# A change to a kernel

A Trainium2 kernel in raw Bass. Each change is traced through the code before it is run; then its result is given, and at the end why.

## The inputs

From the reference program:

~~~python
kernel_name = 'mk_gnn_resnorm_d4_gnn_r16_f038f3'
~~~

The reference program's inputs, by name, type and shape:

~~~text
x: float32 [6250, 32]
src: int32 [200000]
dst: int32 [200000]
edge_attr_32: float32 [200000, 32]
edge_weight: float32 [200000]
L1_gnn_lin0_w: float32 [32, 32]
L1_gnn_lin0_b: float32 [32]
L1_gnn_en1_w: float32 [128, 32]
L1_gnn_en1_b: float32 [128]
L1_gnn_en2_w: float32 [1024, 128]
L1_gnn_en2_b: float32 [1024]
L1_gnn_conv_bias: float32 [32]
L1_gnn_gru_wih: float32 [96, 32]
L1_gnn_gru_whh: float32 [96, 32]
L1_gnn_gru_bih: float32 [96]
L1_gnn_gru_bhh: float32 [96]
L2_gnn_weight: float32 [32, 32]
L2_gnn_bias: float32 [32]
~~~

## The kernel

This version passes the check below. Parts that the changes do not touch are left out, as marked.

~~~python
from contextlib import ExitStack, contextmanager
import concourse.bass as bass
from concourse import mybir
from concourse.alu_op_type import AluOpType as ALU
F32 = mybir.dt.float32
BF16 = mybir.dt.bfloat16
F16 = mybir.dt.float16
I32 = mybir.dt.int32
U32 = mybir.dt.uint32
ACT = mybir.ActivationFunctionType
AX = mybir.AxisListType.X
P = 128
NODES, D, EDGES, K = 6250, 32, 200000, 128
EQ, ET = 125, 1600
NQ, NM = 98, 64
WN = 8
NC = NM // WN
NB, PW = 4, 16
HI, LO = 49, 16
NW = HI * LO
TC, L, BODIES = 16, 4, 38
TP = L * TC * BODIES
TS = TC // 2
JC, JBODIES = 8, 49
JT = L * JC * JBODIES
RING = 64
AT = TS + 1
EC, BATCHES = 8, L * BODIES
OQ, OC = 128, 19
PAD = TP - (EDGES - 1) // P - NW
GATE = 4 * D
META = 5
ROW = META + D
STEPS0, STEPS1, ALPHA, EPS = 3, 6, 0.9, 1e-5
# ... lines 35 to 40 stand in the diff
@contextmanager
def phase(nc, *names):
    with ExitStack() as ctx:
        sems = [ctx.enter_context(nc.semaphore(n)) for n in names]
        with nc.Block() as block:
            yield (block, *sems)
        nc.gpsimd.dma_reset()
        for s in sems:
            nc.gpsimd.sem_clear(s)
        nc.all_engine_barrier()
class Chain:
    def __init__(self, eng, sem, base=0):
        self.eng, self.sem, self.base, self.n = eng, sem, base, 0
    def __call__(self, ins):
        self.n += 1
        ins.then_inc(self.sem, 1)
        self.eng.wait_ge(self.sem, self.base + self.n)
def peeled(eng, count, ahead=1, behind=0):
    yield from range(ahead)
    with eng.Fori(ahead, count - behind) as i:
        yield i
    yield from range(count - behind, count)
def is_first(i):
    return isinstance(i, int) and i == 0
def is_last(i, count):
    return isinstance(i, int) and i == count - 1
def wait_after_first(eng, sem, value):
    if not is_first(value):
        eng.wait_ge(sem, value)
def hold(eng, sem):
    eng.sem_inc(sem, 1)
class Mem:
    pass
def load_nodes(sp, dst, dram, sem):
    sp.dma_start(dst[0:FULL, :], dram[0:FULL * NM, :].rearrange("(q m) f -> q (m f)", m=NM)).then_inc(sem, 16)
    sp.dma_start(dst[FULL:FULL + 1, 0:REST * D],
                 dram[FULL * NM:NODES, :].rearrange("(q m) f -> q (m f)", q=1)).then_inc(sem, 16)
# ... lines 78 to 80 left out
        def _(sp):
            sp.dma_start(m.src[:, :], src.rearrange("(q t) -> q t", t=ET)).then_inc(edges_in, 16)
            sp.dma_start(m.dst[:, :], dst.rearrange("(q t) -> q t", t=ET)).then_inc(edges_in, 16)
            sp.dma_start(m.wcol[:, :], weight.rearrange("(q t) -> q t", t=ET)).then_inc(edges_in, 16)
            sp.wait_ge(edges_in, 48)
        @block.gpsimd
        def _(pool):
            nc.gpsimd.iota(m.iota_i[:, :], [[1, NW]], base=0, channel_multiplier=0).then_inc(iotas, 1)
            nc.gpsimd.iota(m.pcol_i[:, :], [[1, 1]], base=0, channel_multiplier=1).then_inc(iotas, 1)
# ... lines 90 to 170 left out
        def _(act):
            for k in range(8):
                act.wait_ge(turned, k + 1)
                nc.scalar.activation(m.rows_t[:, k, :], m.ps_g[0:RT, k % 4, 0:4 * EQ], ACT.Copy).then_inc(copied, 1)
# ... lines 175 to 251 left out
        attr_in, scattered, win_in = (attr_a, attr_b), (scat_a, scat_b), (win_a, win_b)
# ... lines 253 to 369 left out
        def _(act):
            with act.Fori(0, SBODIES) as i:
                for h in range(2):
                    act.wait_ge(added, i * 2 + h + 1)
                    nc.scalar.activation(m.start_sb[h], m.ps_start, ACT.Copy).then_inc(started, 1)
# ... lines 375 to 378 left out
        rows_in, (meta_kept, masked, degs, deg_sb), deg_out, held_sp = sems[0:4], sems[4:8], sems[8:12], sems[12]
# ... lines 380 to 433 left out
def close_up_sources(nc, m):
    with phase(nc, "numbers", "counted", "turned", "turned_sb", "placed", "summed", "moved", "reached", "totalled",
# ... lines 436 to 438 left out
        def _(sp):
            sp.wait_ge(rounded, 3)
            sp.dma_start(m.need_dram.unsqueeze(0), m.need_i[:, :]).then_inc(kept, 16)
            sp.wait_ge(kept, 16)
            sp.dma_start(m.need_at[:, :], m.need_dram.rearrange("(i k) -> i k", k=L)).then_inc(kept, 16)
            sp.wait_ge(kept, 32)
        @block.gpsimd
        def _(pool):
            nc.gpsimd.iota(m.rows_i[:, :], [[1, JT]], base=0, channel_multiplier=0).then_inc(numbers, 1)
# ... lines 448 to 473 left out
        def _(pe):
# ... lines 475 to 480 left out
            for ch in range(OC):
                mm = nc.tensor.matmul(m.ps_need, m.ones[:, :], m.reached[:, ch, :], start=(ch == 0), stop=(ch == OC - 1))
            mm.then_inc(totalled, 1)
            turn_chunk(0)
            for ch in range(OC):
# ... lines 486 to 489 left out
                for b in range(4):
                    mm = nc.tensor.matmul(m.ps_g[:, b, 0:JT // 4], m.src_turned[ch % 2],
# ... lines 492 to 495 left out
        def _(act):
            for ch in range(OC):
                act.wait_ge(turned, ch + 1)
                if ch >= 2:
                    act.wait_ge(summed, ch - 1)
                nc.scalar.activation(m.src_turned[ch % 2], m.ps_s2[ch % 2][0:OQ, 0:P], ACT.Copy).then_inc(turned_sb, 1)
def owner_of(own, c):
    return own.rearrange("t (q c) -> t c q", c=NC)[:, c, :]
def own_tiles(nc, m, dve, own, named, used):
    for ch in range(OC):
        if ch >= 2:
            dve.wait_ge(used, ch - 1)
        nc.vector.tensor_scalar(own[ch % 2], m.iota[0:OQ, :], m.win_of[:, ch:ch + 1], None, ALU.is_equal).then_inc(named, 1)
def node_degrees(nc, m):
    with phase(nc, "deg_in", "named", "summed", "copied", "rooted", "own") as (
            block, deg_in, named, summed, copied, rooted, own):
        @block.sync
        def _(sp):
            for j in range(3):
                sp.dma_start(m.deg_t[:, :, j * WN:(j + 1) * WN],
                             m.deg_dram[j, :].rearrange("(ch t n) -> t ch n", t=OQ, n=WN)).then_inc(deg_in, 16)
        @block.tensor
        def _(pe):
            pe.wait_ge(deg_in, 48)
            for ch in range(OC):
                pe.wait_ge(named, ch + 1)
                for c in range(NC):
                    mm = nc.tensor.matmul(m.ps_degree[:, c * 3 * WN:(c + 1) * 3 * WN], owner_of(m.own_e[ch % 2], c),
                                          m.deg_t[:, ch, :], start=(ch == 0 and c == 0), stop=(ch == OC - 1),
                                          skip_group_check=True)
                mm.then_inc(summed, 1)
        @block.vector
        def _(dve):
# ... lines 529 to 531 left out
            dve.wait_ge(summed, OC)
            psd = m.ps_degree.rearrange("q (c j n) -> q c j n", c=NC, j=3)
            per = lambda x: x.rearrange("q (c n) -> q c n", c=NC)
            do(V.tensor_copy(per(m.deg_w), psd[:, :, 0, :]))
            do(V.tensor_scalar(m.positive, m.deg_w, 0.0, 2.0 ** 15, ALU.is_gt, ALU.mult))
            do(V.tensor_scalar_max(m.deg_w, m.deg_w, 1e-38))
# ... lines 538 to 543 stand in the diff
                do(V.reciprocal(x, x))
            do(V.tensor_tensor(m.inv_w, m.deg_w, m.positive, ALU.mult))
        @block.scalar
        def _(act):
            act.wait_ge(copied, 1)
# ... lines 549 to 554 stand in the diff
    _, places = nc.values_load_multi_w_load_instructions(
        table, engines=[engine], min_val=0, max_val=(RING - 1) * D,
        skip_runtime_bounds_check_because="place_windows keeps every place within the ring and every block below JT // JC")
    return places
def gather_rows(nc, m, pool, got, landed, room, held):
    for b in range(JT // JC):
        if b >= RING // JC:
            pool.wait_ge(room, b - RING // JC + 1)
            hold(pool, held)
        elif b >= L:
            pool.wait_ge(landed, b - L + 1)
            hold(pool, held)
        for t in range(JC):
            row = b * JC + t
            nc.gpsimd.indirect_dma_start(
                m.xg_ring[:, row % RING * D:(row % RING + 1) * D], None, m.node_dram,
                bass.IndirectOffsetOnAxis(ap=m.src_c[:, row:row + 1], axis=0)).then_inc(got[b % L], 16)
def count_blocks(nc, m, sp, got, landed, copied, room):
    for i in peeled(sp, JBODIES):
        if not is_first(i):
            table = bass.at_runtime_partition(m.need_at[0:1, 0:L], i - 1)
            _, need = nc.values_load_multi_w_load_instructions(
                table, engines=[mybir.EngineType.SP], min_val=0, max_val=2 * L * BODIES - 1,
                skip_runtime_bounds_check_because="close_up_sources keeps every number between 0 and that of the last half batch")
        for j in range(L):
            sp.wait_ge(got[j], i * 16 * JC + 16 * JC)
            sp.sem_inc(landed, 1)
            if not is_first(i):
                sp.wait_ge(copied, (need[j] & 511) + 1)
                sp.sem_inc(room, 1)
def conv_pass(nc, m, after):
    U = TC // 2
    with phase(nc, "got_a", "got_b", "got_c", "got_d", "eh_a", "eh_b", "st_a", "st_b", "st_c", "st_d", "landed", "room",
               "copied", "masked", "twinned", "made", "summed", "g_done", "g_sb", "s_sb", "grouped", "pj_sb", "folded",
               "out_sb", "held_dve", "held_pool") as (block, *sems):
        got, eh_in, stored = sems[0:4], sems[4:6], sems[6:10]
        (landed, room, copied, masked, twinned, made, summed, g_done, g_sb, s_sb, grouped, pj_sb, folded, out_sb,
         held_dve, held_pool) = sems[10:26]
        def skewed(eng, *steps, tail=None, behind=0):
# ... lines 594 to 608 left out
        def _(pool):
            gather_rows(nc, m, pool, got, landed, room, held_pool)
        @block.sync
        def _(sp):
            count_blocks(nc, m, sp, got, landed, copied, room)
        @block.vector
        def _(dve):
            V = nc.vector
            dve.sem_inc(made, 2 * L)
            def meta(n, word):
                return m.meta_t[:, bass.ds(n * TC * 3, TC * 3)].rearrange("s (t r) -> s t r", r=3)[:, :, word]
            def prepare(i, n, h):
# ... lines 621 to 628 left out
                for q in range(2):
                    places = ring_rows(nc, m, mybir.EngineType.DVE, i, h, q)
# ... lines 631 to 709 left out
            def copy_sums(i, n, h):
                act.wait_ge(summed, n + 1 + L)
                act.wait_ge(folded, n + 1)
                for j in range(4):
                    rows = slice(D * j, D * (j + 1))
                    nc.scalar.activation(m.s_diag[h][rows, :, j, :],
                                         m.ps_s[rows, :, j, :], copy).then_inc(s_sb, 1)
# ... lines 717 to 744 left out
def plain_pass(nc, m, weight, after, encode=None):
    per = 2 if weight is not None else 1
    with phase(nc, "got_a", "got_b", "got_c", "got_d", "st_a", "st_b", "st_c", "st_d", "landed", "room", "copied", "masked",
               "summed", "s_sb", "folded", "out_sb", "held_act", "held_pool", "attr_a", "attr_b", "eh_a", "eh_b", "unpacked",
               "turned", "turned_sb", "encoded", "biased", "relu") as (block, *sems):
        got, stored, (landed, room, copied, masked, summed, s_sb, folded, out_sb, held_act, held_pool) = (
            sems[0:4], sems[4:8], sems[8:18])
        attr_in, eh_out, (unpacked, turned, turned_sb, encoded, biased, relu) = sems[18:20], sems[20:22], sems[22:28]
# ... lines 753 to 767 left out
        def _(pool):
            gather_rows(nc, m, pool, got, landed, room, held_pool)
        @block.sync
        def _(sp):
            count_blocks(nc, m, sp, got, landed, copied, room)
# ... lines 773 to 809 left out
        def _(dve):
# ... lines 811 to 813 left out
            def meta(n, word):
                return m.meta_t[:, bass.ds(n * TC * 3, TC * 3)].rearrange("s (t r) -> s t r", r=3)[:, :, word]
# ... lines 816 to 823 left out
            def copy_sums(i, n, h):
                dve.wait_ge(summed, n + 1 + L)
                dve.wait_ge(folded, n + 1)
                for j in range(4):
                    rows = slice(D * j, D * (j + 1))
                    V.tensor_copy(m.s_diag[h][rows, :, j, :],
                                  m.ps_s[rows, :, j, :]).then_inc(s_sb, 1)
            def copy_out(i, n, h):
                dve.wait_ge(folded, n + 1 + L)
                wait_after_first(dve, stored[h], i * 16)
                V.tensor_copy(m.part[h], m.ps_out).then_inc(out_sb, 1)
# ... lines 835 to 854 left out
            if encode is not None:
                dve.sem_inc(unpacked, 2)
                dve.sem_inc(turned_sb, 1)
                dve.sem_inc(biased, 2)
                dve.sem_inc(relu, 1)
# ... lines 860 to 863 left out
        def _(pe):
            mm = nc.tensor.matmul
            pe.sem_inc(summed, L)
            pe.sem_inc(folded, L)
            def sum_and_project(i, n, h):
                pe.wait_ge(copied, 2 * n + 2)
                pe.wait_ge(masked, n * per + per)
                pe.wait_ge(s_sb, n * 4 + 1)
# ... lines 872 to 874 left out
                s.then_inc(summed, 1)
                pe.wait_ge(s_sb, n * 4 + 5)
                pe.wait_ge(out_sb, n + 1)
                mm(m.ps_out, m.s[h], after, start=True, stop=True).then_inc(folded, 1)
            def turn_rows(i, n, h):
# ... lines 880 to 884 left out
                mt.then_inc(turned, 1)
# ... lines 886 to 889 left out
                    me = mm(m.ps_eh[h % 2][:, g, :], m.attr_t[h % 2][:, g * P:(g + 1) * P], m.en1[:, :], start=True, stop=True)
                me.then_inc(encoded, 1)
            if encode is not None:
                pe.sem_inc(turned, 2)
                pe.sem_inc(encoded, 2)
# ... lines 895 to 900 stand in the diff
        bounds = (0, 5, 10, 15, OC)
        @block.sync
        def _(sp):
            parts = m.part_dram.rearrange("(ch t n) o -> t ch (n o)", t=OQ, n=WN)
            for j in range(4):
                a, b = bounds[j], bounds[j + 1]
                sp.dma_start(m.parts[:, a:b, :], parts[:, a:b, :]).then_inc(parts_in[j], 16)
        @block.vector
        def _(dve):
            own_tiles(nc, m, dve, m.own_p, named, agg)
        @block.tensor
        def _(pe):
            for ch in range(OC):
# ... lines 914 to 916 left out
                for c in range(NC):
                    mm = nc.tensor.matmul(m.agg_of[c], owner_of(m.own_p[ch % 2], c), m.parts[:, ch, :],
                                          start=(ch == 0 and c % 2 == 0), stop=(ch == OC - 1),
                                          skip_group_check=True)
                mm.then_inc(agg, 1)
            pe.wait_ge(agg, OC)
def by_node(x, rows=NM):
    return x.unsqueeze(2).broadcast_to([NQ, rows, D])
def by_feature(x, rows=NM):
    return x[:, 0:D].unsqueeze(1).broadcast_to([NQ, rows, D])
def feats(x):
    return x.rearrange("q (m f) -> q m f", f=D)
def layer_norm(nc, m, do, to_act, from_act, x, y):
    V = nc.vector
# ... lines 931 to 948 left out
def load_everything(nc, m, x, w):
    with phase(nc, "cleared", "loaded") as (block, cleared, loaded):
        @block.vector
        def _(dve):
            do = Chain(dve, cleared)
            for t in (m.x, m.en1, m.lin0, m.gru_i, m.gru_h):
                do(nc.vector.memset(t, 0.0))
        @block.sync
        def _(sp):
# ... lines 958 to 963 left out
            def spread(x, rows, times):
# ... lines 965 to 974 left out
            for j in range(4):
                rows = slice(D * j, D * (j + 1))
# ... lines 977 to 986 left out
        def _(dve):
            do = Chain(dve, own)
            V = nc.vector
            do(V.tensor_tensor(m.gate_b[:, 0:2 * D], m.bias_i[:, 0:2 * D], m.bias_h[:, 0:2 * D], ALU.add))
            do(V.tensor_copy(m.gate_b[:, 2 * D:3 * D], m.bias_i[:, 2 * D:3 * D]))
            do(V.tensor_copy(m.gate_b[:, 3 * D:GATE], m.bias_h[:, 2 * D:3 * D]))
def propagate(nc, m):
    def scaled_state(src):
        with phase(nc, "ready", "stored", "own") as (block, ready, stored, own):
            @block.vector
            def _(dve):
                do = Chain(dve, own)
                do(nc.vector.tensor_tensor(feats(m.y), feats(src), by_node(m.inv_w), ALU.mult))
                dve.sem_inc(ready, 1)
            @block.sync
# ... lines 1002 to 1008 stand in the diff
            def _(dve):
                V = nc.vector
                do = Chain(dve, own)
                do(V.tensor_scalar_mul(m.y, m.x, 1.0 - ALPHA))
                for c in range(NB):
                    part = slice(c * PW * D, (c + 1) * PW * D)
# ... lines 1015 to 1018 left out
                do(V.tensor_tensor(feats(m.y), feats(m.h), by_node(m.inv_w), ALU.mult))
                dve.sem_inc(ready, 1)
            @block.sync
            def _(sp):
                store_nodes(sp, m, m.y, ready, stored)
# ... lines 1024 to 1030 stand in the diff
    with phase(nc, "to_act", "from_act", "own") as (block, to_act, from_act, own):
        @block.vector
        def _(dve):
            layer_norm(nc, m, Chain(dve, own), to_act, from_act, m.x, m.h)
        @block.scalar
        def _(act):
            root_for_norm(nc, m, act, to_act, from_act)
def turn(nc, m, pe, x, out_i, turned, turned_sb):
    for c in range(NB):
# ... lines 1040 to 1042 left out
        for j in range(4):
            mm = nc.tensor.transpose(m.ps_s2[s % 2][:, j * NQ:(j + 1) * NQ], x[:, (4 * c + j) * P:(4 * c + j + 1) * P],
                                     m.ident[0:NQ, 0:NQ])
        mm.then_inc(turned, 1)
def copy_turned(nc, m, act, out, out_i, turned, turned_sb):
    for c in range(NB):
        s = out_i * NB + c
        act.wait_ge(turned, s + 1)
        nc.scalar.activation(out[:, 4 * c:4 * c + 4, :], m.ps_s2[s % 2][:, 0:4 * NQ].rearrange("p (j q) -> p j q", q=NQ),
                             ACT.Copy).then_inc(turned_sb, 1)
def first_state(nc, m):
    with phase(nc, "turned", "turned_sb", "out_ps", "biased", "ready", "stored") as (
            block, turned, turned_sb, out_ps, biased, ready, stored):
        @block.tensor
        def _(pe):
            turn(nc, m, pe, m.x, 0, turned, turned_sb)
            pe.wait_ge(turned_sb, NB)
            for c in range(NB):
                for j in range(4):
                    mm = nc.tensor.matmul(m.agg[c][:, j * P:(j + 1) * P], m.turned_m[:, 4 * c + j, :], m.lin0,
                                          start=True, stop=True)
            mm.then_inc(out_ps, 1)
        @block.scalar
        def _(act):
            copy_turned(nc, m, act, m.turned_m, 0, turned, turned_sb)
            act.wait_ge(biased, NB)
            nc.scalar.activation(m.h, m.h, ACT.Relu).then_inc(ready, 1)
        @block.vector
        def _(dve):
            dve.wait_ge(out_ps, 1)
            for c in range(NB):
                nc.vector.tensor_tensor(feats(m.h[:, c * PW * D:(c + 1) * PW * D]), feats(m.agg[c]),
                                        by_feature(m.lin0_b, PW), ALU.add).then_inc(biased, 1)
        @block.sync
        def _(sp):
            store_nodes(sp, m, m.h, ready, stored)
def gru(nc, m):
    gates = m.gates.rearrange("q (m g) -> q m g", g=GATE)
    part = lambda j: gates[:, :, j * D:(j + 1) * D]
    with phase(nc, "biased", "relu", "turned", "turned_sb", "gate_ps", "gate_sb", "sig", "pre_n", "tanh",
# ... lines 1083 to 1085 left out
        def _(dve):
# ... lines 1087 to 1103 left out
            dve.sem_inc(ready, 1)
        @block.scalar
        def _(act):
# ... lines 1107 to 1115 left out
            nc.scalar.activation(part(2), part(2), ACT.Tanh).then_inc(tanh, 1)
# ... lines 1117 to 1129 left out
        def _(sp):
            store_nodes(sp, m, m.h, ready, stored)
def convolve(nc, m):
    first_state(nc, m)
    with nc.Fori(0, STEPS1):
        conv_pass(nc, m, m.en2_b)
# ... lines 1136 to 1154 stand in the diff
            V = nc.vector
            do = Chain(dve, own)
            for c in range(NB):
                do(V.tensor_tensor(feats(m.h[:, c * PW * D:(c + 1) * PW * D]), feats(m.agg[c]),
                                   by_node(m.inv_in[:, c * PW:(c + 1) * PW], PW), ALU.mult))
            do(V.tensor_tensor(feats(m.h), feats(m.h), by_feature(m.b2), ALU.add))
            do(V.tensor_scalar_max(m.h, m.h, 0.0))
# ... lines 1162 to 1178 stand in the diff
        @block.sync
        def _(sp):
            sp.dma_start(out[0:FULL * NM, :].rearrange("(q m) f -> q (m f)", m=NM),
                         m.x[0:FULL, :]).then_inc(stored, 16)
            sp.dma_start(out[FULL * NM:NODES, :].rearrange("(q m) f -> q (m f)", q=1),
                         m.x[FULL:FULL + 1, 0:REST * D]).then_inc(stored, 16)
            sp.wait_ge(stored, 32)
def build(nc, x, src, dst, attr, weight, w, out):
    m = Mem()
    with ExitStack() as whole:
        def make(stack):
            def sb(name, shape, dt=F32, halves=0):
                if halves:
                    return [stack.enter_context(nc.sbuf_tensor(f"sb_{name}{i}", shape, dt))[:] for i in range(halves)]
                return stack.enter_context(nc.sbuf_tensor(f"sb_{name}", shape, dt))[:]
            return sb
        sb = make(whole)
        dram = lambda name, shape, dt=F32: nc.dram_tensor(name, shape, dt, kind="Internal").ap()
        m.slots = dram("slots", [P * TP, ROW])
        m.eh_dram = dram("eh", [P, TP * K])
        m.node_dram = dram("node_rows", [NQ * NM, D])
        m.part_dram = dram("parts", [TP * WN, D])
        m.deg_dram = dram("degree_parts", [3, TP * WN])
        m.row_dram = dram("window_counts", [NW])
# ... lines 1203 to 1208 stand in the diff
        m.agg = [banks4[0:NQ, c, :] for c in range(NB)]
        m.agg_of = [banks4[0:NQ, c // 2, (c % 2) * WN * D:(c % 2 + 1) * WN * D] for c in range(NC)]
        m.ps_pair = [banks4[:, b, :].rearrange("k (t i n) -> k t i n", t=2, n=WN) for b in range(4)]
        m.ps_s = banks_s[:, 0, 0:TC * WN].rearrange("p (a j n) -> p a j n", j=4, n=WN)
        m.ps_out = banks_s[:, 1, 0:D]
# ... lines 1214 to 1217 left out
        m.ps_count = banks_s[0:HI, 0, 0:ST * LO]
        m.ps_src = banks_s[0:NQ, 1, 0:NM]
        m.ps_base = [banks4[0:EQ, b, 0:ST * LO] for b in range(2)]
        m.ps_start = banks4[0:HI, 2, 0:ST * LO]
        m.ps_turn = banks_p[:, 0, 0:EC * D]
# ... lines 1223 to 1228 stand in the diff
        m.ring_at, m.need_at = sb("ring_at", [BODIES, 2 * L * AT], I32), sb("need_at", [JBODIES, L], I32)
# ... lines 1230 to 1237 stand in the diff
            m.meta = sb("meta", [EQ, ET * META])
            m.pcol = sb("pcol", [P, 1])
            m.before = sb("before", [P, P])
            m.zero_b = sb("zero_b", [1, P], BF16)
            m.count, m.starts, m.total = sb("count", [HI, ST * LO]), sb("starts", [HI, ST * LO]), sb("total", [HI, LO])
# ... lines 1243 to 1264 left out
                m.win_row = sb("win_row", [EQ, ST * EQ], F16, halves=2)
# ... lines 1266 to 1268 left out
                m.ahead, m.win_now = sb("ahead", [EQ, ST], halves=2), sb("win_now", [EQ, ST], halves=2)
# ... lines 1270 to 1272 left out
                m.rows = sb("rows", [EQ, ST, ROW], halves=2)
# ... lines 1274 to 1279 left out
        sb = make(whole)
        m.src_c, m.meta_t = sb("src_c", [P, JT], U32), sb("meta_t", [P, TP * 3])
        m.mask = sb("mask", [P, TC, WN], halves=L)
        eh = sb("eh_sb", [P, 2, TC * K])
        m.eh = [eh[:, h] for h in range(2)]
        m.en1, m.en1_b = sb("en1", [P, 4 * K]), sb("en1_b", [P, 4 * K])
        m.x, m.h, m.y = (sb(n, [NQ, NM * D]) for n in ("x_sb", "h_sb", "y_sb"))
        m.en2, m.en2_b, m.w2 = sb("en2", [K, D, D]), sb("en2_b", [P, D]), sb("w2", [P, D])
# ... lines 1288 to 1292 left out
        with ExitStack() as encode:
            sb = make(encode)
            m.src_t = sb("src_t", [P, TP])
            m.rows_i, m.rows_f = sb("rows_i", [P, JT], I32), sb("rows_f", [P, JT])
            m.ones, m.reached = sb("ones", [OQ, 1]), sb("reached", [OQ, OC, JT // JC])
            m.need_f, m.need_i = sb("need_f", [1, JT // JC]), sb("need_i", [1, JT // JC], I32)
            m.into, m.src_turned = sb("into", [OQ, JT], halves=2), sb("src_turned", [OQ, P], halves=2)
            m.rowin = sb("rowin", [P, TC * ROW], halves=L)
# ... lines 1301 to 1313 stand in the diff
        m.s_diag = sb("s", [P, TC // 4, 4, WN], halves=L)
# ... lines 1315 to 1321 stand in the diff
        spare = spread[:, 0:32 * NQ].rearrange("p (a g q) -> p a g q", a=2, q=NQ)
        m.turned_m, m.turned_h = spare[:, 0], spare[:, 1]
        with phase(nc, "own") as (block, own):
            @block.vector
            def _(dve):
                do = Chain(dve, own)
                for x in m.s:
                    do(nc.vector.memset(x, 0.0))
# ... lines 1330 to 1334 left out
def kernel(x, src, dst, edge_attr_32, edge_weight, L1_gnn_lin0_w, L1_gnn_lin0_b, L1_gnn_en1_w, L1_gnn_en1_b,
# ... lines 1336 to 1342 left out
    def put(name, a):
        arrays[name] = np.ascontiguousarray(a)
        return nc.dram_tensor(name, arrays[name].shape, mybir.dt.from_np(arrays[name].dtype), kind="ExternalInput").ap()
# ... lines 1346 to 1359 left out
~~~

## The check

Each version is built for the chip and then run in the instruction-level simulator with its race detector on. The run must end, and the outputs must be finite and agree with the reference within bounds. A version can fail by a data race, a semaphore race, a deadlock, NaN or inf, wrong values, a read of memory that it has not written, or a refusal by the build. The simulator fills memory that was never written with NaN and refuses most reads of bytes that still belong to an earlier tile.

## Change 1, to the kernel above

~~~diff
--- before.py
+++ after.py
@@ -35,6 +35,9 @@
 ST, SBODIES = 16, 50
 HT, HBODIES = 40, 20
 RT = ET // 16
+BLOCKS = NQ * NM // P
+CODES, CELLS = BLOCKS * WN, BLOCKS * P
+SLOTS, THIRDS, HOTS = NW // LO, 3, 4
 FULL = NODES // NM
 REST = NODES - FULL * NM
 assert EQ * ET == EDGES and TP >= EDGES // P + NW and JT * P >= EDGES and JT % 4 == 0 and OQ * OC == TP and NW == NQ * NC and 2 * EC == TC and NB * PW == NM
@@ -538,6 +541,8 @@
             do(V.tensor_scalar_add(per(m.inv_self), psd[:, :, 1, :], 1.0))
             do(V.tensor_scalar_max(per(m.inv_in), psd[:, :, 2, :], 1.0))
             do(V.tensor_scalar_max(m.inv_out, m.deg_out[:, :], 1.0))
+            do(V.tensor_copy(per(m.own_edges), psd[:, :, 2, :]))
+            do(V.tensor_tensor(per(m.own_edges), per(m.own_edges), psd[:, :, 1, :], ALU.subtract))
             dve.sem_inc(copied, 1)
             dve.wait_ge(rooted, 4)
             for x in (m.deg_w, m.inv_self, m.inv_in, m.inv_out):
@@ -549,6 +554,65 @@
             nc.scalar.activation(m.deg_w, m.deg_w, ACT.Sqrt, scale=2.0 ** 30).then_inc(rooted, 1)
             for x in (m.inv_self, m.inv_in, m.inv_out):
                 nc.scalar.activation(x, x, ACT.Sqrt).then_inc(rooted, 1)
+def name_cells(nc, m):
+    T = L * TC
+    with phase(nc, "filled", "win_out", "win_in", "placed", "coded") as (block, filled, win_out, win_in, placed, coded):
+        @block.sync
+        def _(sp):
+            sp.wait_ge(filled, 2)
+            sp.dma_start(m.win_dram.rearrange("(a b) -> a b", a=TC), m.filling[:, :]).then_inc(win_out, 16)
+            sp.wait_ge(win_out, 16)
+            sp.dma_start(m.win_dram[2 * TC:2 * TC + TP].rearrange("(ch t) -> t ch", t=OQ), m.win_of[:, :],
+                         allow_slow_non_contiguous=True).then_inc(win_out, 16)
+            sp.wait_ge(win_out, 32)
+            sp.dma_start(m.all_win[0:BODIES, 0:T],
+                         m.win_dram[2 * TC:2 * TC + TP].rearrange("(i e) -> i e", e=T)).then_inc(win_in, 16)
+            ends = m.win_dram.rearrange("(b e) -> b e", e=TC)[:, TC - 1:TC]
+            for k in range(2):
+                sp.dma_start(m.all_win[:, T + k * L:T + k * L + L],
+                             ends[1 - k:1 - k + BATCHES + L, :].rearrange("(i g) e -> i (g e)", g=L),
+                             allow_slow_non_contiguous=True).then_inc(win_in, 16)
+            sp.wait_ge(win_in, 48)
+        @block.vector
+        def _(dve):
+            V = nc.vector
+            V.memset(m.filling[:, :], float(NW - 1)).then_inc(filled, 1)
+            V.memset(m.all_win[:, :], float(NW - 1)).then_inc(filled, 1)
+            meta = m.meta_t.rearrange("s (t r) -> s t r", r=3)
+            code = m.meta_t.bitcast(F16).rearrange("s (t r) -> s t r", r=6)
+            step = Chain(dve, coded)
+            step(V.tensor_copy(m.cell_i[:, :], m.src_t[:, :]))
+            step(V.tensor_scalar(m.cell_j[:, :], m.cell_i[:, :], 7, 3, ALU.logical_shift_right, ALU.logical_shift_left))
+            step(V.tensor_copy(m.cell[:, :], m.cell_j[:, :]))
+            step(V.tensor_tensor(m.cell[:, :], m.cell[:, :], meta[:, :, 0], ALU.add))
+            step(V.tensor_tensor(m.cell[:, :], m.cell[:, :], meta[:, :, 2], ALU.mult))
+            step(V.tensor_scalar_add(code[:, :, 4], m.cell[:, :], -1.0))
+            step(V.tensor_scalar(m.cell_j[:, :], m.cell_i[:, :], P - 1, None, ALU.bitwise_and))
+            step(V.tensor_copy(code[:, :, 5], m.cell_j[:, :]))
+            step(V.tensor_copy(m.codes[:, :], m.iota[:, 0:CODES]))
+            do = Chain(dve, placed)
+            dve.wait_ge(win_in, 48)
+            do(V.tensor_scalar_min(m.all_win[:, :], m.all_win[:, :], float(NW - 1)))
+            do(V.tensor_copy(m.all_i[:, :], m.all_win[:, :]))
+            do(V.tensor_scalar(m.all_slot[:, :], m.all_i[:, :], 4, 0xffff, ALU.logical_shift_right, ALU.bitwise_and))
+            do(V.tensor_copy(m.slot[:, :], m.all_slot[:, :]))
+            do(V.tensor_scalar(m.all_i[:, :], m.all_i[:, :], LO - 1, 3, ALU.bitwise_and, ALU.logical_shift_left))
+            do(V.tensor_copy(m.all_win[:, :], m.all_i[:, :]))
+            done = m.slot[:, T:T + L]
+            flush = m.flush_f.rearrange("i (g k) -> i g k", k=3)
+            do(V.tensor_tensor(flush[:, :, 2], m.slot[:, T + L:T + 2 * L], done, ALU.is_gt))
+            do(V.tensor_scalar_add(done, done, 1.0))
+            do(V.tensor_scalar_mul(flush[:, :, 1], done, float(P)))
+            do(V.tensor_scalar_mul(m.third[:, :], m.slot[:, :], 43.0))
+            do(V.tensor_copy(m.all_i[:, :], m.third[:, :]))
+            do(V.tensor_scalar(m.all_i[:, :], m.all_i[:, :], 7, 0xffff, ALU.logical_shift_right, ALU.bitwise_and))
+            do(V.tensor_copy(m.third[:, :], m.all_i[:, :]))
+            do(V.scalar_tensor_tensor(m.third[:, :], m.third[:, :], -float(THIRDS), m.slot[:, :], ALU.mult, ALU.add))
+            do(V.tensor_scalar_mul(m.third[:, :], m.third[:, :], float(CELLS)))
+            do(V.tensor_copy(flush[:, :, 0], m.third[:, T:T + L]))
+            do(V.tensor_copy(m.flush_at[:, :], m.flush_f[:, :]))
+            do(V.tensor_tensor(m.third[:, 0:T], m.third[:, 0:T], m.all_win[:, 0:T], ALU.add))
+            do(V.tensor_copy(m.place_at[:, :], m.third[0:BODIES, 0:T]))
 def ring_rows(nc, m, engine, i, h, q):
     first = (2 * h + q) * AT
     table = bass.at_runtime_partition(m.ring_at[0:1, first:first + AT], i)
@@ -895,6 +959,216 @@
                 skewed(pe, (turn_rows, 0), (encode_rows, 1), (sum_and_project, 0))
             else:
                 skewed(pe, (sum_and_project, 0))
+def adjacency_pass(nc, m):
+    with phase(nc, "win_in", "kept", "cleared") as (block, win_in, kept, cleared):
+        @block.sync
+        def _(sp):
+            sp.dma_start(m.win_row, m.win_dram[2 * TC:2 * TC + TP].unsqueeze(0).broadcast_to([P, TP])).then_inc(win_in, 16)
+            sp.wait_ge(win_in, 16)
+        @block.vector
+        def _(dve):
+            V = nc.vector
+            V.memset(m.keep[:, 0:1], 0.0).then_inc(kept, 1)
+            dve.wait_ge(win_in, 16)
+            V.tensor_tensor(m.keep[:, 1:TP], m.win_row[:, 1:TP], m.win_row[:, 0:TP - 1], ALU.is_equal).then_inc(kept, 1)
+            dve.wait_ge(kept, 2)
+            V.memset(m.cells, 0.0).then_inc(cleared, 1)
+            dve.wait_ge(cleared, 1)
+    with phase(nc, "got_a", "got_b", "got_c", "got_d", "st_a", "st_b", "st_c", "st_d", "landed", "room", "copied", "masked",
+               "summed", "s_sb", "folded", "out_sb", "held_act", "held_pool", "coded", "hot", "tabled", "added", "flushed_a", "flushed_b") as (
+            block, *sems):
+        got, stored = sems[0:4], sems[4:8]
+        (landed, room, copied, masked, summed, s_sb, folded, out_sb, held_act, held_pool, coded, hot, tabled, added,
+         *flushed) = sems[8:24]
+        def skewed(eng, *steps):
+            for i in peeled(eng, BODIES, ahead=2):
+                for h in range(L):
+                    for f, lag in steps:
+                        if h >= lag:
+                            f(i, i * L + h - lag, h - lag)
+                        elif not is_first(i):
+                            f(i - 1, i * L + h - lag, h - lag + L)
+            for late in range(max(lag for _, lag in steps)):
+                for f, lag in steps:
+                    if lag > late:
+                        h = L + late - lag
+                        f(BODIES - 1, (BODIES - 1) * L + h, h)
+        @block.gpsimd
+        def _(pool):
+            gather_rows(nc, m, pool, got, landed, room, held_pool)
+        @block.sync
+        def _(sp):
+            count_blocks(nc, m, sp, got, landed, copied, room)
+        @block.scalar
+        def _(act):
+            def flush(i, b, h):
+                table = bass.at_runtime_partition(m.flush_at[0:1, 3 * h:3 * h + 3], i)
+                _, (third, row, done) = nc.values_load_multi_w_load_instructions(
+                    table, engines=[mybir.EngineType.Activation], min_val=0, max_val=SLOTS * P,
+                    skip_runtime_bounds_check_because="name_cells keeps the third below THIRDS * CELLS and the row below (SLOTS + 1) * P")
+                act.wait_ge(added, b * TC)
+                act.dma_start(m.cells_dram[bass.ds(row, P), :], m.cells[:, bass.ds(third, CELLS)],
+                              cond=done).then_inc(flushed[h % 2], 16)
+            def copy_rows(i, n, h):
+                for q in range(2):
+                    places = ring_rows(nc, m, mybir.EngineType.Activation, i, h, q)
+                    if q == 0:
+                        act.wait_ge(summed, n + 1)
+                        hold(act, held_act)
+                    act.wait_ge(landed, (places[TS] & 255) + 1)
+                    hold(act, held_act)
+                    for t in range(TS):
+                        c = nc.scalar.activation(m.xs[h][:, (q * TS + t) * D:(q * TS + t + 1) * D],
+                                                 m.xg_ring[:, bass.ds(places[t], D)], ACT.Copy)
+                    c.then_inc(copied, 1)
+            def copy_sums(i, n, h):
+                act.wait_ge(summed, n + 1 + L)
+                act.wait_ge(folded, n + 1)
+                for j in range(4):
+                    rows = slice(D * j, D * (j + 1))
+                    nc.scalar.activation(m.s_diag[h][rows, :, j, :],
+                                         m.ps_s[rows, :, j, :], ACT.Copy).then_inc(s_sb, 1)
+            def copy_out(i, n, h):
+                act.wait_ge(folded, n + 1 + L)
+                wait_after_first(act, stored[h], i * 16)
+                nc.scalar.activation(m.part[h], m.ps_out, ACT.Copy).then_inc(out_sb, 1)
+                act.wait_ge(out_sb, n + 1)
+                act.dma_start(m.part_dram[bass.ds(n * TC * WN, TC * WN), :], m.part[h]).then_inc(stored[h], 16)
+            def copy_and_flush(i, n, h):
+                copy_rows(i, n, h)
+                if not (is_first(i) and h == 0):
+                    flush(i, n, h)
+            skewed(act, (copy_and_flush, 0), (copy_sums, 1), (copy_out, 2))
+            flush(BODIES, BATCHES, 0)
+            act.wait_ge(flushed[1], 8 * BATCHES)
+            act.dma_start(m.cells_dram[0:P, :], m.cells[:, 0:CELLS]).then_inc(flushed[1], 16)
+            act.wait_ge(flushed[0], 8 * BATCHES)
+            act.wait_ge(flushed[1], 8 * BATCHES + 16)
+            for h in range(L):
+                act.wait_ge(stored[h], BODIES * 16)
+        @block.vector
+        def _(dve):
+            V = nc.vector
+            def meta(n, word):
+                return m.meta_t[:, bass.ds(n * TC * 3, TC * 3)].rearrange("s (t r) -> s t r", r=3)[:, :, word]
+            def cells_from(place):
+                return m.cells[:, bass.ds(place, CELLS)].rearrange("p (s x) -> p s x", x=P)[:, :, 0:WN]
+            def masks(i, n, h):
+                dve.wait_ge(summed, n + 1)
+                V.tensor_tensor(m.mask[h], meta(n, 0).unsqueeze(2).broadcast_to([P, TC, WN]),
+                                m.node1[:, :].unsqueeze(1).broadcast_to([P, TC, WN]), ALU.is_equal).then_inc(masked, 1)
+                dve.wait_ge(masked, n * 2 + 1)
+                V.tensor_tensor(m.mask[h], m.mask[h], meta(n, 1).unsqueeze(2).broadcast_to([P, TC, WN]),
+                                ALU.mult).then_inc(masked, 1)
+            def add_cells(i, n, h):
+                table = bass.at_runtime_partition(m.place_at[0:1, h * TC:(h + 1) * TC], i)
+                _, places = nc.values_load_multi_w_load_instructions(
+                    table, engines=[mybir.EngineType.DVE], min_val=0, max_val=(THIRDS - 1) * CELLS + (LO - 1) * WN,
+                    skip_runtime_bounds_check_because="name_cells keeps every place within the thirds")
+                codes = m.meta_t.bitcast(F16)[:, bass.ds(n * TC * 6, TC * 6)].rearrange("s (t r) -> s t r", r=6)
+                V.tensor_copy(m.code[h % 2].rearrange("s (t k) -> s t k", k=2), codes[:, :, 4:6]).then_inc(coded, 1)
+                dve.wait_ge(coded, n + 1)
+                def name(t):
+                    if t >= HOTS:
+                        dve.wait_ge(tabled, n * TC + t - HOTS + 1)
+                    V.tensor_scalar(m.hot_row[t % HOTS], m.codes[:, 0:P], m.code[h % 2][:, 2 * t + 1:2 * t + 2], None,
+                                    ALU.is_equal).then_inc(hot, 1)
+                    V.tensor_scalar(m.hot_code[t % HOTS], m.codes[:, :], m.code[h % 2][:, 2 * t:2 * t + 1], None,
+                                    ALU.is_equal).then_inc(hot, 1)
+                def add(t):
+                    dve.wait_ge(tabled, n * TC + t + 1)
+                    if not (is_first(i) and h == 0 and t == 0):
+                        dve.wait_ge(added, n * TC + t)
+                    here = cells_from(places[t])
+                    V.scalar_tensor_tensor(here, here, m.keep[:, bass.ds(n * TC + t, 1)], m.ps_cells[t % HOTS],
+                                           ALU.mult, ALU.add).then_inc(added, 1)
+                ahead = HOTS - 1
+                for t in range(ahead):
+                    name(t)
+                if not (is_first(i) and h < 2):
+                    dve.wait_ge(flushed[1 - h % 2], 8 * n - 8 * (h % 2))
+                for t in range(TC):
+                    if t + ahead < TC:
+                        name(t + ahead)
+                    add(t)
+            skewed(dve, (masks, 0), (add_cells, 0))
+        @block.tensor
+        def _(pe):
+            mm = nc.tensor.matmul
+            pe.sem_inc(summed, L)
+            pe.sem_inc(folded, L)
+            def sum_rows(i, n, h):
+                pe.wait_ge(copied, 2 * n + 2)
+                pe.wait_ge(masked, n * 2 + 2)
+                if not (is_first(i) and h == 0):
+                    pe.wait_ge(s_sb, n * 4)
+                for a in range(TC // 4):
+                    s = mm(m.ps_s[:, a, :, :], m.xs[h][:, a * P:(a + 1) * P], m.mask[h][:, 4 * a:4 * a + 4, :],
+                           start=True, stop=True)
+                s.then_inc(summed, 1)
+            def project(i, n, h):
+                pe.wait_ge(s_sb, n * 4 + 4)
+                if not (is_first(i) and h == 0):
+                    pe.wait_ge(out_sb, n)
+                mm(m.ps_out, m.s[h], m.fold, start=True, stop=True).then_inc(folded, 1)
+            def table_cells(i, n, h):
+                for t in range(TC):
+                    pe.wait_ge(hot, n * 2 * TC + 2 * t + 2)
+                    if not (is_first(i) and h == 0 and t < HOTS):
+                        pe.wait_ge(added, n * TC + t - HOTS + 1)
+                    mm(m.ps_cells[t % HOTS], m.hot_row[t % HOTS], m.hot_code[t % HOTS], start=True,
+                       stop=True).then_inc(tabled, 1)
+            skewed(pe, (table_cells, 0), (sum_rows, 0), (project, 1))
+def dense_pass(nc, m, own_dram, after):
+    with phase(nc, "rows_in", "slot_a", "slot_b", "used", "named", "done", "kept") as (
+            block, rows_in, slot_a, slot_b, used, named, done, kept):
+        slot_in = (slot_a, slot_b)
+        def by_slot(eng):
+            for i in peeled(eng, SLOTS // 2):
+                for h in range(2):
+                    yield i, i * 2 + h, h
+            yield SLOTS // 2, SLOTS - 1, 0
+        @block.sync
+        def _(sp):
+            for x, dram in ((m.x_rows, m.node_dram), (m.own_rows, own_dram)):
+                sp.dma_start(x.rearrange("p (s f) -> p s f", f=D), dram.rearrange("(s p) f -> p s f", p=P)).then_inc(rows_in, 16)
+            for i, n, h in by_slot(sp):
+                if not is_first(i):
+                    sp.wait_ge(used, n - 1)
+                sp.dma_start(m.slot_cells[h], m.cells_dram[bass.ds(n * P, P), :]).then_inc(slot_in[h], 16)
+            sp.wait_ge(rows_in, 32)
+        @block.vector
+        def _(dve):
+            dve.wait_ge(rows_in, 32)
+            for i, n, h in by_slot(dve):
+                if not is_first(i):
+                    dve.wait_ge(used, n - 1)
+                nc.vector.tensor_copy(m.own_now[h], m.own_rows[:, bass.ds(n * D, D)]).then_inc(named, 1)
+        @block.tensor
+        def _(pe):
+            mm = nc.tensor.matmul
+            pe.wait_ge(rows_in, 32)
+            for i, n, h in by_slot(pe):
+                if not is_first(i):
+                    pe.wait_ge(kept, n - 1)
+                pe.wait_ge(slot_in[h], i * 16 + 16)
+                for b in range(BLOCKS):
+                    j = b % 4
+                    mm(m.ps_dense[h][D * j:D * (j + 1), :], m.x_rows[:, b * D:(b + 1) * D],
+                       m.slot_cells[h][:, b * P:(b + 1) * P], start=(b < 4), stop=(j != 1 and b >= BLOCKS - 4))
+                pe.wait_ge(named, n + 1)
+                mm(m.ps_dense[h][D:2 * D, :], m.own_now[h], m.ident[:, :], start=False, stop=True).then_inc(used, 1)
+            pe.wait_ge(kept, SLOTS)
+            by_column = m.turned.rearrange("p (q m) -> p m q", m=NM)
+            for c in range(NM):
+                last = mm(m.agg[c // PW][:, c % PW * D:(c % PW + 1) * D], by_column[:, c, :], after, start=True, stop=True)
+            last.then_inc(done, 1)
+            pe.wait_ge(done, 1)
+        @block.scalar
+        def _(act):
+            for i, n, h in by_slot(act):
+                act.wait_ge(used, n + 1)
+                nc.scalar.activation(m.turned[:, bass.ds(n * P, P)], m.ps_dense[h], ACT.Copy).then_inc(kept, 1)
 def add_tiles(nc, m):
     with phase(nc, "parts_a", "parts_b", "parts_c", "parts_d", "named", "agg") as (block, *sems):
         parts_in, named, agg = sems[0:4], sems[4], sems[5]
@@ -1002,7 +1276,10 @@
             def _(sp):
                 store_nodes(sp, m, m.y, ready, stored)
     def step(encode):
-        plain_pass(nc, m, 1, m.fold, encode)
+        if encode is not None:
+            plain_pass(nc, m, 1, m.fold, encode)
+        else:
+            adjacency_pass(nc, m)
         add_tiles(nc, m)
         with phase(nc, "ready", "stored", "own") as (block, ready, stored, own):
             @block.vector
@@ -1024,7 +1301,7 @@
     scaled_state(m.x)
     step(0)
     step(1)
-    with nc.Fori(2, STEPS0):
+    for _ in range(2, STEPS0):
         step(None)
     norm_phase(nc, m)
 def norm_phase(nc, m):
@@ -1136,19 +1413,27 @@
         add_tiles(nc, m)
         gru(nc, m)
     norm_phase(nc, m)
-def scale_and_store(nc, m, by):
-    with phase(nc, "ready", "stored", "own") as (block, ready, stored, own):
-        @block.vector
-        def _(dve):
-            Chain(dve, own)(nc.vector.tensor_tensor(feats(m.y), feats(m.x), by_node(by), ALU.mult))
+def scale_and_store(nc, m, by, own_edges=None):
+    with phase(nc, "ready", "stored", "own_ready", "own_stored", "own") as (
+            block, ready, stored, own_ready, own_stored, own):
+        @block.vector
+        def _(dve):
+            do = Chain(dve, own)
+            do(nc.vector.tensor_tensor(feats(m.y), feats(m.x), by_node(by), ALU.mult))
             dve.sem_inc(ready, 1)
+            if own_edges is not None:
+                do(nc.vector.tensor_tensor(feats(m.h), feats(m.y), by_node(own_edges), ALU.mult))
+                dve.sem_inc(own_ready, 1)
         @block.sync
         def _(sp):
             store_nodes(sp, m, m.y, ready, stored)
+            if own_edges is not None:
+                sp.wait_ge(own_ready, 1)
+                sp.dma_start(m.own_dram.rearrange("(q m) f -> q (m f)", m=NM), m.h).then_inc(own_stored, 16)
+                sp.wait_ge(own_stored, 16)
 def graph_conv(nc, m):
-    scale_and_store(nc, m, m.inv_out)
-    plain_pass(nc, m, None, m.w2)
-    add_tiles(nc, m)
+    scale_and_store(nc, m, m.inv_out, m.own_edges)
+    dense_pass(nc, m, m.own_dram, m.w2)
     with phase(nc, "own") as (block, own):
         @block.vector
         def _(dve):
@@ -1162,17 +1447,15 @@
     norm_phase(nc, m)
 def self_loop_conv(nc, m):
     scale_and_store(nc, m, m.inv_self)
-    plain_pass(nc, m, 2, m.fold)
-    add_tiles(nc, m)
+    dense_pass(nc, m, m.node_dram, m.fold)
     with phase(nc, "own") as (block, own):
         @block.vector
         def _(dve):
             V = nc.vector
             do = Chain(dve, own)
             for c in range(NB):
-                part = slice(c * PW * D, (c + 1) * PW * D)
-                do(V.tensor_tensor(m.h[:, part], m.agg[c], m.y[:, part], ALU.add))
-            do(V.tensor_tensor(feats(m.h), feats(m.h), by_node(m.inv_self), ALU.mult))
+                do(V.tensor_tensor(feats(m.h[:, c * PW * D:(c + 1) * PW * D]), feats(m.agg[c]),
+                                   by_node(m.inv_self[:, c * PW:(c + 1) * PW], PW), ALU.mult))
     norm_phase(nc, m)
 def store_result(nc, m, out):
     with phase(nc, "stored") as (block, stored):
@@ -1203,6 +1486,9 @@
         m.win_rows, m.whi_rows = dram("window_rows", [ET * EQ], F16), dram("window_digits", [ET * EQ], F16)
         m.ring_of_dram, m.block_of_dram = (dram(n, [TP], I32) for n in ("ring_places", "row_blocks"))
         m.need_dram = dram("tiles_needed", [JT // JC], I32)
+        m.win_dram = dram("tile_windows", [TC * (BATCHES + 2 * L)])
+        m.cells_dram = dram("adjacency", [(SLOTS + 1) * P, CELLS])
+        m.own_dram = dram("own_rows", [NQ * NM, D])
         psum = lambda name, n: whole.enter_context(nc.psum_tensor(name, [P, n, 512], F32))[:]
         banks4, banks_s, banks_p = psum("banks4", 4), psum("banks_s", 2), psum("banks_p", 2)
         m.ps_g = banks4
@@ -1223,6 +1509,8 @@
         m.ps_deg = [banks4[0:3, b, 0:TC * WN] for b in range(2)]
         m.ps_eh = [banks4[:, 2 * b:2 * b + 2, :] for b in range(2)]
         m.ps_need = banks_p[0:1, 0, 0:JT // JC]
+        m.ps_cells = [banks4[:, b, 0:CODES].rearrange("p (s x) -> p s x", x=WN) for b in range(HOTS)]
+        m.ps_dense = [banks_s[:, h, 0:P] for h in range(2)]
         m.ps_degree = banks4[0:NQ, 1, 0:NC * 3 * WN]
         m.iota, m.win_of = sb("iota", [P, NW]), sb("win_of", [OQ, OC])
         m.row_of = sb("row_of", [OQ, OC])
@@ -1230,8 +1518,10 @@
         m.ident = sb("ident", [P, P])
         m.node1, m.fold = sb("node1", [P, WN]), sb("fold", [P, D])
         m.deg_out = sb("deg_out", [NQ, NM])
-        m.deg_w, m.positive, m.inv_w, m.inv_self, m.inv_in, m.inv_out, m.stat = (
-            sb(n, [NQ, NM]) for n in ("deg_w", "positive", "inv_w", "inv_self", "inv_in", "inv_out", "stat"))
+        m.deg_w, m.positive, m.inv_w, m.inv_self, m.inv_in, m.inv_out, m.own_edges, m.stat = (
+            sb(n, [NQ, NM]) for n in ("deg_w", "positive", "inv_w", "inv_self", "inv_in", "inv_out", "own_edges", "stat"))
+        m.place_at, m.flush_at = sb("place_at", [BODIES, L * TC], I32), sb("flush_at", [BODIES + 1, 3 * L], I32)
+        m.codes = sb("codes", [P, CODES], F16)
         with ExitStack() as setup:
             sb = make(setup)
             m.win, m.whi, m.wlo, m.shi, m.slo = (sb(n, [EQ, ET]) for n in ("win", "whi", "wlo", "shi", "slo"))
@@ -1301,13 +1591,30 @@
             m.deg_s = sb("deg_s", [3, TC * WN], halves=L)
             m.deg_t = sb("deg_t", [OQ, OC, 3 * WN])
             m.own_e = sb("own_e", [OQ, NW], halves=2)
+            m.cell_i, m.cell_j, m.cell = sb("cell_i", [P, TP], I32), sb("cell_j", [P, TP], I32), sb("cell", [P, TP])
+            m.filling = sb("filling", [TC, BATCHES + 2 * L])
+            m.all_win, m.slot, m.third = (sb(n, [BODIES + 1, L * TC + 2 * L]) for n in ("all_win", "slot", "third"))
+            m.all_i, m.all_slot = (sb(n, [BODIES + 1, L * TC + 2 * L], I32) for n in ("all_i", "all_slot"))
+            m.flush_f = sb("flush_f", [BODIES + 1, 3 * L])
             unpack_rows(nc, m)
             close_up_sources(nc, m)
             node_degrees(nc, m)
+            name_cells(nc, m)
         sb = make(whole)
         m.xg_ring = sb("xg", [P, RING * D])
         m.xs = sb("xs", [P, TC * D], halves=L)
-        spread, g = sb("spread", [P, 2, TS, D, WN]), sb("g", [P, 2, D, 2 * TC, WN])
+        ns, ng = 2 * TS * D * WN, 2 * D * 2 * TC * WN
+        work = sb("work", [P, ns + ng])
+        spread = work[:, 0:ns].rearrange("p (h t i n) -> p h t i n", h=2, i=D, n=WN)
+        g = work[:, ns:ns + ng].rearrange("p (h i t n) -> p h i t n", h=2, i=D, n=WN)
+        m.cells, m.win_row = work[:, 0:THIRDS * CELLS + P], work[:, 0:TP]
+        m.keep = eh.rearrange("p h x -> p (h x)")[:, 0:TP]
+        m.hot_row, m.hot_code = sb("hot_row", [P, P], BF16, halves=HOTS), sb("hot_code", [P, CODES], BF16, halves=HOTS)
+        m.code = sb("code", [P, 2 * TC], halves=2)
+        m.slot_cells = [work[:, h * CELLS:(h + 1) * CELLS] for h in range(2)]
+        m.turned = work[:, 2 * CELLS:3 * CELLS]
+        m.x_rows, m.own_rows = (eh[:, h, 0:BLOCKS * D] for h in range(2))
+        m.own_now = sb("own_now", [P, D], halves=2)
         m.spread, m.g = [spread[:, h] for h in range(2)], [g[:, h] for h in range(2)]
         m.parts = g[0:OQ, 0].rearrange("p i t n -> p (i t n)")[:, 0:OC * WN * D].rearrange("p (ch x) -> p ch x", ch=OC)
         m.gates = g[0:NQ, 1].rearrange("p i t n -> p (i t n)")
@@ -1315,7 +1622,7 @@
         m.s = [x.rearrange("p a j n -> p (a j n)") for x in m.s_diag]
         m.part = sb("part", [P, D], halves=L)
         m.pj = sb("pj", [P, 2 * P], halves=2)
-        spread = spread.rearrange("p h t i n -> p (h t i n)")
+        spread = work[:, 0:ns]
         m.attr, m.attr_t = ([spread[:, h * EC * D:(h + 1) * EC * D] for h in pair] for pair in ((0, 1), (2, 3)))
         m.row_buf = [spread[:, 4 * EC * D + h * EC * ROW:4 * EC * D + (h + 1) * EC * ROW] for h in range(2)]
         m.own_p = [spread[0:OQ, h * NW:(h + 1) * NW] for h in range(2)]
~~~

### Trace

1. The hunks in order.
- Constants: BLOCKS = 6272/128 = 49, CODES = 392, CELLS = 6272, SLOTS = 49, THIRDS 3, HOTS 4.
- `node_degrees`: two DVE ops fill `own_edges` from `ps_degree`.
- `name_cells`: `win_dram`, `all_win`, `place_at`, `flush_at`, `codes`, and word 2 of `meta_t` rewritten as two fp16 values.
- `adjacency_pass`: replaces the unencoded `plain_pass`; uses 24 semaphores, `ps_cells` (banks4 0-3), `cells`, `keep`, hot tiles, `cells_dram`.
- `dense_pass`: `slot_cells`, `x_rows`, `own_rows`, `ps_dense`, `turned`, `agg`.
- `step`, `scale_and_store`, `graph_conv`, `self_loop_conv`: calls exchanged; `own_dram` added.
- `build`: new tensors; `spread` and `g` become views of `work`.

2. Is `win_dram` filled before it is read, and do the shapes fit? It has 16·160 = 2560 words; `filling` is [16,160]. `win_of` lands at 32..2463 after `win_out` 16, and reads follow `win_out` 32. For k = 0, `ends[1:157]` is 156 = 39·4 entries, fitting [39,4]. Entry n is word 16(n+1)+15, tile 16n-1: the last tile of batch n-1. For k = 1 it is the last tile of batch n-2. Row 38 outside these columns keeps the memset value, ordered by `filled` 2. `dve.wait_ge(win_in, 48)` covers all three DMAs.

3. Are the tables right? `done` is a view of `slot`, raised by one before `third` is formed, so row = (s+1)·128 and third = (s+1) mod 3 belong to the slot just finished, where s is the newer slot. The flag is older > newer, so windows must descend; the sorting lines are left out. Division: 47·43 = 2021 gives 15, 48·43 = 2064 gives 16, 49·43 = 2107 gives 16; all floors by 3 are right. Row 49·128 exists because `cells_dram` has 50 slots of rows. Place ends at most at 2·6272+120+6272 = 18936, below 18944.

4. Is `max_val=SLOTS * P` = 6272 wrong for `third`, which reaches 12544? The declared range is too small, but the runtime check is skipped. The static extents it gives, 6272+6272 in `cells` and 6272+128 in `cells_dram`, fit. No printed line derives an address from the bound, so a residual doubt only.

5. Does the rewritten word 2 still have readers? `cell` is multiplied by the old word 2 before `code[:, :, 4]` overwrites it, each op in `Chain`. Values -1..391 and 0..127 are exact in fp16. The old reader, `plain_pass(nc, m, 2, ...)`, is removed; the remaining calls pass weight 1. Conv's mask lines are left out.

6. Adjacency phase setup. `win_row` and `cells` share `work`; `dve.wait_ge(kept, 2)` precedes the memset, and `cleared` is awaited. The semaphore slice: 8 + 14 names + two `flushed` = 24, agreeing.

7. Can a hot tile be overwritten while PE reads it? At t = 4, `name` waits for `tabled` n·16+1, so matmul 0 is done. For t < 4, the preceding batch's `add(15)` has awaited all its matmuls. PE at t waits for `hot` 32n+2t+2 and for `added` n·16+t-3, freeing bank t%4. `add(t)` waits for `tabled` and the previous `added`, which orders its read-modify-write. One bank holds 392 fp32. The DVE operation takes one PSUM tensor, one SBUF tensor and a [P,1] scalar, which the Trainium skill's PSUM page allows. PE and DVE work in different banks, or in the same one with these waits between.

8. Can a flush meet an add on the same third? A flush at batch n waits for `added` 16n and reads slot s+1. A slot has 16 windows, and the assertion on TP together with PAD suggests one tile or more for each; then a batch drops at most one slot. Batch n touches s and s-1, and batch n+1 may touch s-2, the same third as s+1. For n+1 odd, the wait is `flushed[0]` ≥ 8(n+1)-8 = 8n: even batches 2..n make n/2 flushes, 8n exactly. For n+1 even, `flushed[1]` ≥ 8(n+1), also exact. Flush n+2 waits for `added` 16(n+2), so flush n was awaited already: no two DMAs in flight share a count. That is the mixing the DMA page warns of, and it is excluded.

9. The tail: `flush(38, 152, 0)` gives flushed[0] even batches 2..152, 76·16 = 1216 = 8·152; flushed[1] has 76·16, then 1232 after slot 0 is stored. Slot 0 is third 0, and `added` 2432 was awaited. A conditional DMA must still count when skipped; how `cond` does that is not printed.

10. Could the engines deadlock? At step n ACT runs copy_rows(n), flush(n), copy_sums(n-1), copy_out(n-2); PE runs table(n), sum(n), project(n-1); DVE runs masks(n), add(n). Flush(n) needs add(n-1), which needs flush(n-1). Sum(n) needs `s_sb` 4n, from copy_sums(n-1), which needs sum(n-1) and project(n-5) through the L credit. Project(n-1) needs `out_sb` n-1, from copy_out(n-2), which needs project(n-2). Every edge points backwards. Tail calls produce copy_sums(151), copy_out(150), copy_out(151), project(151). The loop closes without a cycle.

11. Dense pass. `by_slot` gives n = 0,1, the loop, then n = 48 with i = 24. At n = 48 `slot_a` needs 400 = 25·16, which is produced. Buffer reuse waits `used` n-1, meaning slot n-2 done; PSUM reuse waits `kept` n-1. Quadrants: b = 45,46,47,48 use j = 1,2,3,0; the own matmul is the deferred stop of j = 1. Start at b < 4 clears only its own quadrant, per the skill's zero-region rule, so the four groups in one bank are independent. Output starts are 0, 32, 64 and 96, legal column tiles.

12. Indices: `cells_dram[slot*128+p, s*128+x]` is source s·128+p, destination slot·128+x; `x_rows` uses the same split. `turned` columns are node = q·64+m, and `by_column[:, c, :]` is [128,98], matching `agg`. The stacked `fold` or `w2` adds the four quadrants. Self edges are masked out of the cells and return through `own_edges·y` in `graph_conv`; the self-loop convolution adds y once for each node instead. Bytes: `turned` ends at 18816 of 20480 in `work`. `node_dram` rows 6250..6271 are read now; `store_nodes` is left out, though `m.y` covers them.

13. Are rows of `cells_dram` all written? Slots 48..1 by the conditional flushes and 0 by the last DMA, before any `dense_pass`, provided `propagate` comes first; the caller's order is left out. Views of `work` keep the former layouts. SBUF growth is some 6 KiB; the total cannot be formed.

14. Weighing: no fault is certain or even demonstrated. Doubts are the `cond` DMA, the small bound, merging `g e`, and the [P,49,8] output against a [P,392] moving operand. The riskiest access is the flush reading a third that DVE will reuse, closed by `dve.wait_ge(flushed[1 - h % 2], 8 * n - 8 * (h % 2))`. A pass is forecast.

Verdict before the run: it passes the check (chance of passing: 73 in 100).

### Result

The version passed the check. It also gave the right result on a Trainium2 chip.

## Why change 1 passed

A near version failed with a semaphore race:

~~~text
SemaphoreRace: PE (I-39942) waits for semaphore $185 ch_a >= 16, which can be met by SP (I-39786) (incremented it to 16) and also by SP (I-39792) (incremented it to 112): on hardware the wait may pass after either.
~~~

From that version to this one (the hunks that bear on the fault; 3 others are left out):

~~~diff
--- before.py
+++ after.py
@@ -1138,7 +1136,5 @@
                 if not is_first(i):
                     sp.wait_ge(used, n - 1)
-                for k in range(per):
-                    sp.dma_start(m.chunk[h * per + k], m.cells_dram[bass.ds(n * P, P), k * CB * P:(k + 1) * CB * P]
-                                 ).then_inc(chunk_in[h], 16)
+                sp.dma_start(m.slot_cells[h], m.cells_dram[bass.ds(n * P, P), :]).then_inc(slot_in[h], 16)
             sp.wait_ge(rows_in, 32)
         @block.vector
@@ -1156,11 +1152,9 @@
                 if not is_first(i):
                     pe.wait_ge(kept, n - 1)
-                for k in range(per):
-                    pe.wait_ge(chunk_in[h], i * 16 * per + (k + 1) * 16)
-                    for c in range(CB):
-                        b = k * CB + c
-                        j = b % 4
-                        mm(m.ps_dense[h][D * j:D * (j + 1), :], m.x_rows[:, b * D:(b + 1) * D],
-                           m.chunk[h * per + k][:, c * P:(c + 1) * P], start=(b < 4), stop=(j != 1 and b >= BLOCKS - 4))
+                pe.wait_ge(slot_in[h], i * 16 + 16)
+                for b in range(BLOCKS):
+                    j = b % 4
+                    mm(m.ps_dense[h][D * j:D * (j + 1), :], m.x_rows[:, b * D:(b + 1) * D],
+                       m.slot_cells[h][:, b * P:(b + 1) * P], start=(b < 4), stop=(j != 1 and b >= BLOCKS - 4))
                 pe.wait_ge(named, n + 1)
                 mm(m.ps_dense[h][D:2 * D, :], m.own_now[h], m.ident[:, :], start=False, stop=True).then_inc(used, 1)
~~~

The easiest place to break is the pair of load semaphores in `dense_pass`. SP sends one DMA per slot, `.then_inc(slot_in[h], 16)`, and PE waits `i * 16 + 16`. Before slot n (n ≥ 2) goes out, SP waits `used` ≥ n-1. The last matmul of slot n-2 gives that count, after PE awaited slot n-2's own load on the same semaphore. So one DMA at most is in flight per semaphore, and the count can come only from the load meant. The deciding rule is in the skill's DMA page: a DMA's 16 increments come from engines that finish independently, so DMAs in flight together need separate semaphores, or one wait for their total.

The near version sent `per` = 7 chunk DMAs (112/16, by the message) on one `chunk_in[h]`, with no wait between them, and PE waited for each chunk in turn. The message names that: `ch_a >= 16` could be met by I-39786 (to 16) or I-39792 (to 112 = 7·16). The wait could then pass with chunk 0 partly unloaded. That hazard on a chip was not run.

The flush counts obey the same rule: `dve.wait_ge(flushed[1 - h % 2], 8 * n - 8 * (h % 2))` stands between two flushes of one semaphore, since the later flush waits for `added`.

The trace in hindsight. Step 8 closed shared counts for the flushes. Step 11 printed the deciding wait, `used` n-1, only as "Buffer reuse", without asking whether two loads share `slot_in[h]`.

Step 10, "add(n-1), which needs flush(n-1)", is false: add(n-1) needs flush(n-2), as step 8's counts show; the edges still point backwards.

Step 13, "SBUF growth is some 6 KiB", counts only the lasting 6016 bytes. The `encode` scope adds 3·9728 + 640 + 1440 + 48 = 31312 bytes for a while. Step 12's "Bytes" are fp32 words: per partition, `turned` ends at byte 75264 of 81920.

The pass settles for these inputs the `cond` counts, the small `max_val`, the `(g e)` view and the `[P,49,8]` shape. Descending windows, one slot per batch and unwritten cell rows rested on left-out lines or guesses.

To carry over. When a change adds DMA loads or stores that share a semaphore, check that each earlier one was awaited in full before the next is issued, or that the wait asks for the total of all in flight; otherwise intermediate waits do not tell which transfer landed.
